# A change to a kernel

A Trainium2 kernel in raw Bass. Each change is traced through the code before it is run; then its result is given, and at the end why.

## The inputs

From the reference program:

~~~python
kernel_name = 'mk_vit_tower_cls_d1_tok_img256_r4_5b6f8b'
~~~

The reference program's inputs, by name, type and shape:

~~~text
x: float32 [64, 1, 112, 112]
cls_tok: float32 [1, 1, 64]
L0_tok_W: float32 [7, 64]
L0_tok_b: float32 [64]
L0_attn_qkv_w: float32 [192, 64]
L0_attn_qkv_b: float32 [192]
L0_attn_proj_w: float32 [64, 64]
L0_attn_proj_b: float32 [64]
L0_attn_logit_scale: float32 [8]
L0_attn_mlp1_w: float32 [96, 2]
L0_attn_mlp1_b: float32 [96]
L0_attn_mlp2_w: float32 [8, 96]
L0_attn_mlp2_b: float32 [8]
L0_ffn_Wq_pk: float32 [64, 512]
L0_ffn_pk_keys: float32 [2, 64, 8, 32]
L0_ffn_Wq: float32 [64, 512]
L0_ffn_keys_table: float32 [32768, 64]
L0_ffn_values_table: float32 [32768, 64]
L0_ffn_Wo: float32 [512, 64]
~~~

## The kernel

This version passes the check below. Parts that the changes do not touch are left out, as marked.

~~~python
from contextlib import ExitStack
import numpy as np
import concourse.bass as bass
# ... lines 4 to 9 stand in the diff
B, IMG, C = 64, 112, 64
GRID = 8
L = GRID * GRID + 1
H, HD = 8, 8
META = 96
NK, DK, TOPK = 64, 32, 16
NB = B
CH = NK * NK // 128
HK = NK // 2
QUADS = HK // 4
ORDER = [0, 2, 1, 3]
PASSES = [5, 7, 7, 7, 7, 7, 7, 7, 5, 5]
FIRST = [sum(PASSES[:p]) for p in range(len(PASSES))]
NMAX = max(PASSES)
TP = NMAX * L + 1
# ... lines 25 to 32 stand in the diff
R0 = 4
R1 = 3
NCAND = R0 * TOPK + (TOPK - R0) * R1
LOWEST = -3.0e38
MASKED = -1.0e30
EXP_CAP = 80.0
# ... lines 39 to 57 stand in the diff
    return sum(1 for start in TILE_START if start + TURN < g)
def fold_at(q, step):
    early, late = q - step - FOLD, q - step - FOLD_LATE
    if early % 2 == 0 and 0 <= early < 2 * FOLD_EARLY:
# ... lines 62 to 71 left out
def shape_constants():
    def resize(n):
        scale = n / GRID
# ... lines 75 to 95 left out
    causal = np.where(np.arange(L)[None, :] <= np.arange(L)[:, None], 0.0, MASKED)
    return {
        "filters": filters.T,
        "rel": rel,
        "spread": spread.reshape(128, QUADS * 128),
        "ident": np.eye(128),
# ... lines 102 to 107 stand in the diff
        def sb(name, shape, dt=F32):
            return ctx.enter_context(nc.sbuf_tensor(name, shape, dt))
        def sem(name):
            return ctx.enter_context(nc.semaphore(name))
        consts_in, spread_in = sem("consts_in"), sem("spread_in")
        tables_in = [sem(f"table{h}_in") for h in range(H)]
        set_mm, set_act, set_dve, set_pool = sem("set_mm"), sem("set_act"), sem("set_dve"), sem("set_pool")
        bias_put, bias_in = sem("bias_put"), sem("bias_in")
        fold_turned, fold_copied, fold_mm, fold_out = (
# ... lines 117 to 125 left out
        kx_ready, s_mm, s_add, s_red, s_sub = sem("kx_ready"), sem("s_mm"), sem("s_add"), sem("s_red"), sem("s_sub")
        s_exp, s_sum, s_inv = sem("s_exp"), sem("s_sum"), sem("s_inv")
        pt_mm, pt_out, o_mm, o_out = sem("pt_mm"), sem("pt_out"), sem("o_mm"), sem("o_out")
        ot_mm, ot_out, proj_mm, h2_ready = sem("ot_mm"), sem("ot_out"), sem("proj_mm"), sem("h2_ready")
        sc_mm, sc_out, best_ready, cand_ready = sem("sc_mm"), sem("sc_out"), sem("best_ready"), sem("cand_ready")
        top_ready, pool_link, shift_ready, sc_shifted = (
            sem("top_ready"), sem("pool_link"), sem("shift_ready"), sem("sc_shifted"))
        z_ready, rz_ready, rz_put, rz_in = sem("z_ready"), sem("rz_ready"), sem("rz_put"), sem("rz_in")
        hi_ready, lo_ready, st_mm, st_ready, st_copied = (
# ... lines 135 to 140 stand in the diff
            sem("s2_sum"), sem("s2_inv"), sem("p2_ready"), sem("pt2_mm"), sem("pt2_out"))
        v2_mm, v2_out, o2_mm, ffn_added = sem("v2_mm"), sem("v2_out"), sem("o2_mm"), sem("ffn_added")
        y_mm, y_out, y_stored = sem("y_mm"), sem("y_out"), sem("y_stored")
        table = sb("table", [128, H, CH, 128])
        spread = sb("spread", [128, QUADS * 128], F32R)
        spread_f = table[:, H - 1, 0:QUADS, :].rearrange("p c n -> p (c n)")
        ident = sb("ident", [128, 128])
# ... lines 148 to 152 left out
        head_of = sb("head_of", [128, 2 * H])
# ... lines 154 to 158 left out
        causal = sb("causal", [L, L])
        pk_q, pk_k = (table[0:DK, H - 2, 0:8, :].rearrange("p c n -> p (c n)").rearrange("p (g n) -> p g n", g=16),
                      table[0:DK, H - 2, 8:16, :].rearrange("p c n -> p (c n)").rearrange("p (g n) -> p g n", g=16))
        w_sim = sb("w_sim", [128, H, 2 * NK])
        w_fold = sb("w_fold", [128, H, 128])
        w_q2 = table[0:C, H - 2, 16:20, :].rearrange("p c n -> p (c n)")
        eps, mean = sb("eps", [128, 1]), sb("mean", [128, 1])
# ... lines 166 to 174 stand in the diff
        s2, pt2 = sb("s2", [L, NMAX * L + 1]), sb("pt2", [L, TP])
        y_sb, v2 = s2, sb("v2", [L, NMAX * C + 1])
        sc = sb("sc", [128, SCR, 2 * NK])
        best = sb("best", [128, 2, 2, TOPK])
        rest = sb("rest", [128, 2, NK])
        cand, cand_rest = sb("cand", [128, NCAND]), sb("cand_rest", [128, NCAND])
# ... lines 181 to 186 stand in the diff
        qk = sb("qk", [128, TP])
        vf = sb("vf", [L, NMAX, C])
        scratch = sb("scratch", [128, 4 * TP])
        image = scratch[0:IMG, 0:NMAX * IMG].rearrange("p (b x) -> p b x", b=NMAX)
        rows, maps = scratch[0:IMG, 784:1008], scratch[:, 1008:1064]
        sq = scratch[:, 0:TP]
        inv = scratch[0:L, 0:NMAX * 128].rearrange("p (b c) -> p b c", b=NMAX)
        expo, pt = (scratch[0:L, 0:2 * TP].rearrange("p (a n) -> p a n", a=2),
# ... lines 195 to 201 stand in the diff
        red = sb("red", [L, 2, 2, NMAX])
        ps = ctx.enter_context(nc.psum_tensor("ps", [128, 8, 512], F32))
        def bank(stage, p):
            return {"scores": 0, "weights": FR, "output": 1}[stage] if p == 0 else FR
        def tokens(p):
            return PASSES[p] * L
        def of_image(ap, b):
            return ap[:, b * L:(b + 1) * L]
# ... lines 210 to 216 left out
        consts_sp = [(filters[:, :], "filters"), (ident[:, :], "ident"), (mlp2[:, :], "mlp2"), (w_q2, "w_q2"),
                     (w_tok[:, :, :].rearrange("p j c -> p (j c)"), "w_tok"), (tok_b, "tok_b"),
                     (cls_tok, "cls_tok"), (center[C:128, 0:C], "center")]
# ... lines 220 to 226 stand in the diff
            def load_image(p):
                if p >= 1:
                    sp.wait_ge(ln_ready, 2 * p)
                sp.dma_start(image[:, 0:PASSES[p], :], x_v[:, FIRST[p]:FIRST[p] + PASSES[p], :]).then_inc(image_in, 16)
            def load_table(h):
                for x, (a, b) in enumerate([(0, 0), (0, 1), (1, 1), (1, 0)]):
                    for o in range(4):
                        first, c = NK * (o % 2) + HK * b, 16 * a + 8 * (o // 2)
                        sp.dma_start(table[HK * o:HK * o + HK, h, QUADS * x:QUADS * x + QUADS, :]
# ... lines 236 to 252 stand in the diff
                if k >= 1:
                    sp.wait_ge(st_copied, 64 * k)
                for x, fast, slow in [(1, 2, 0), (3, 0, 2)]:
                    sp.dma_start(st[0:C, k % 2, x, :].bitcast(F32), st[0:C, k % 2, fast, :].bitcast(F32))\
                        .then_inc(st_copied, 16)
                    sp.dma_start(st[C:128, k % 2, x, :].bitcast(F32), st[C:128, k % 2, slow, :].bitcast(F32))\
                        .then_inc(st_copied, 16)
# ... lines 260 to 269 left out
            for h in range(H - 2):
# ... lines 271 to 276 left out
                if h == 1:
                    sp.wait_ge(bias_put, 16)
                    rows = bias_dram[L - 1:L - 1 + L * BIAS_PITCH].rearrange("(l h j) -> l h j", l=L, h=H)
                    sp.dma_start(pos_bias[:, :, :], rows[:, :, 0:L]).then_inc(bias_in, 16)
            sp.wait_ge(consts_in, CONSTS)
            sp.wait_ge(spread_in, 16)
            sp.wait_ge(set_mm, 4)
            sp.wait_ge(set_dve, 2)
            for h in range(H - 2, H):
                load_table(h)
            for k in range(HEADS + 1):
# ... lines 288 to 307 stand in the diff
            pool.wait_ge(set_pool, 7)
            P.memset(w_fold[0:C, :, C:128], 0.0).then_inc(set_pool, 1)
            P.memset(center[0:C, :], 0.0).then_inc(set_pool, 1)
            P.memset(w_proj[0:C, 0:C], 0.0).then_inc(set_pool, 1)
            pool.wait_ge(set_pool, 10)
            P.memset(center[C:128, C:128], 0.0).then_inc(set_pool, 1)
            P.memset(w_proj[C:128, :], 0.0).then_inc(set_pool, 1)
# ... lines 315 to 320 left out
            def front(p, q):
                n, t, base = PASSES[p], tokens(p), H * p
                if q == NRM + 4:
                    pool.wait_ge(nrm_inv, p + 1)
                    P.tensor_copy(inv[:, 0:n, :].rearrange("p b (h d) -> p b h d", d=HD),
                                  by_image(nrm[:, 0:n * 2 * H], n).unsqueeze(3).to_broadcast([L, n, 2 * H, HD]))\
                        .then_inc(nrm_spread, 1)
# ... lines 328 to 336 stand in the diff
                    pool.wait_ge(s_red, base + j + 1)
                    e = by_image(expo[:, j % 2, 0:t], n)
                    P.tensor_tensor(e, e, red[:, j % 2, 0, 0:n].unsqueeze(2).to_broadcast([L, n, L]),
                                    ALU.subtract).then_inc(s_sub, 1)
            def candidates(n, tt):
                pool.wait_ge(best_ready, 6 * (n + 1))
                if n >= 1:
                    pool.wait_ge(top_ready, 5 * (n - 1) + 2)
                b0, b1 = best[0:tt, n % 2, 0, :], best[0:tt, n % 2, 1, :]
                P.tensor_tensor(cand[0:tt, 0:R0 * TOPK].rearrange("p (a b) -> p a b", a=R0),
                                b0[:, 0:R0].unsqueeze(2).to_broadcast([tt, R0, TOPK]),
                                b1.unsqueeze(1).to_broadcast([tt, R0, TOPK]), ALU.add)
                P.tensor_tensor(cand[0:tt, R0 * TOPK:NCAND].rearrange("p (a b) -> p a b", b=R1),
                                b0[:, R0:TOPK].unsqueeze(2).to_broadcast([tt, TOPK - R0, R1]),
                                b1[:, 0:R1].unsqueeze(1).to_broadcast([tt, TOPK - R0, R1]), ALU.add)\
                    .then_inc(cand_ready, 1)
            def threshold(n, tt):
                tp, sn = top[0:tt, n % SCR, :], stat[0:tt, n % SCR, :]
                pool.wait_ge(top_ready, 5 * (n + 1))
                P.tensor_scalar(sn[:, 1:2], tp[:, 15:16], tp[:, 16:17], -0.5, ALU.add, ALU.mult)
                P.tensor_scalar(sn[:, 0:1], sn[:, 0:1], ROUNDING, tp[:, 15:16], ALU.mult, ALU.subtract)\
                    .then_inc(pool_link, 1)
                pool.wait_ge(pool_link, 2 * n + 1)
                P.tensor_scalar(sn[:, 0:1], sn[:, 0:1], sn[:, 1:2], tp[:, 0:1], ALU.min, ALU.add)\
                    .then_inc(pool_link, 1)
                pool.wait_ge(pool_link, 2 * n + 2)
                P.tensor_scalar(sn[:, 1:2], sn[:, 0:1], EXP_CAP, tp[:, 0:1], ALU.min, ALU.subtract)\
                    .then_inc(shift_ready, 1)
                pool.wait_ge(shift_ready, n + 1)
                P.tensor_scalar(sc[0:tt, n % SCR, 0:NK], sc[0:tt, n % SCR, 0:NK], sn[:, 1:2], None, ALU.add)\
# ... lines 367 to 375 stand in the diff
                s = by_image(s2[:, 0:n * L], n)
                if u == 6:
                    pool.wait_ge(s2_red, a + 1)
                    P.tensor_tensor(s, s, red2[:, 0, 0:n].unsqueeze(2).to_broadcast([L, n, L]), ALU.subtract)\
                        .then_inc(s2_sub, 1)
                if u == 11:
# ... lines 382 to 397 stand in the diff
                    front(p, q)
        @block.tensor
        def _(pe):
            mm = nc.tensor.matmul
            tr = nc.tensor.transpose
            pe.wait_ge(consts_in, CONSTS)
            mm(ps[0:META, 0, 0:2 * L - 1], mlp1, rel, start=True, stop=True).then_inc(set_mm, 1)
# ... lines 405 to 436 left out
            def front(p, q):
                alone, n, t, base = p == 0, PASSES[p], tokens(p), H * p
# ... lines 439 to 479 left out
                if j is not None:
                    pe.wait_ge(kx_ready, base + j + 1)
                    if j >= 1:
# ... lines 483 to 489 stand in the diff
                    pe.wait_ge(s_exp, base + j + 1)
                    if j >= 1:
                        pe.wait_ge(pt_out, base + j)
# ... lines 493 to 514 left out
            def fold(q):
# ... lines 516 to 525 left out
                if g is not None:
                    h = g // (CH // 4)
                    pe.wait_ge(fold_copied, g + 1)
                    if g >= 2:
                        pe.wait_ge(fold_out, g - 1)
                    for i in range(4):
                        last = mm(ps[0:128, ACC + g % 2, i * 128:(i + 1) * 128], turned_keys[:, g % 2, i, :],
# ... lines 533 to 539 stand in the diff
                if k % H == 0:
                    pe.wait_ge(ln_ready, 2 * p + 2)
                if k % H == 2:
                    pe.wait_ge(xh_ready, p + 1)
                src = hx if k % H < 2 else xh
# ... lines 545 to 559 stand in the diff
                    pe.wait_ge(st_ready, TILE_BASE[k + 1])
                if g == FOLD_BANK[0]:
                    pe.wait_ge(fold_copied, GROUPS)
                if c == CH // 2:
# ... lines 564 to 570 stand in the diff
                k, c = g // CH, g % CH
                pe.wait_ge(w_ready, g + 1)
                if g == 0:
# ... lines 574 to 586 stand in the diff
                    if a % H == 0:
                        pe.wait_ge(xh_ready, a // H + 1)
                    for b in range(n):
                        last = mm(of_image(ps[0:L, AT, :], b), of_image(xh, b), of_image(kv, b), start=True, stop=True)
# ... lines 591 to 613 left out
            for g, k, u, p, q in slots():
# ... lines 615 to 617 left out
                    add_rows(g - 1)
                if tile_at(g, 0):
# ... lines 620 to 625 stand in the diff
                    front(p, q)
                if p == 0:
                    fold(q)
        @block.scalar
        def _(act):
            A = nc.scalar.activation
# ... lines 632 to 655 left out
            def front(p, q):
                n, t, base = PASSES[p], tokens(p), H * p
# ... lines 658 to 706 left out
            def scores(n, tt):
                act.wait_ge(sc_mm, n + 1)
                if n >= SCR:
                    act.wait_ge(st_mm, n - SCR + 1)
                A(sc[0:tt, n % SCR, :], ps[0:tt, TK, 0:128], ACT.Copy).then_inc(sc_out, 1)
            def partition_sum(n, tt):
                act.wait_ge(shift_ready, n + 1)
                A(cand_e[0:tt, :], top[0:tt, n % SCR, 0:TOPK], ACT.Exp, bias=stat[0:tt, n % SCR, 1:2],
# ... lines 715 to 726 stand in the diff
                A(st[:, k % 2, 0:4:2, t * tt:(t + 1) * tt],
                  ps[0:128, TK, 0:2 * tt].rearrange("p (x t) -> p x t", x=2), ACT.Copy).then_inc(st_ready, 1)
            def exp_unit(g):
                act.wait_ge(a_ready, g + 1)
                if g == 0:
# ... lines 732 to 738 stand in the diff
                if u == 7:
                    act.wait_ge(v2_mm, a + 1)
                    A(v2[:, 0:n * C], ps[0:L, AT, 0:n * C], ACT.Copy).then_inc(v2_out, 1)
                if u == 8:
                    act.wait_ge(s2_sub, a + 1)
                    A(s2[:, 0:n * L], s2[:, 0:n * L], ACT.Exp).then_inc(s2_exp, 1)
                if u == 14:
                    act.wait_ge(pt2_mm, a + 1)
                    A(pt2[:, 0:n * L], ps[0:L, AT, 0:n * L], ACT.Copy).then_inc(pt2_out, 1)
# ... lines 748 to 767 stand in the diff
                    front(p, q)
                if p == 0:
                    fold(q)
        @block.vector
        def _(dve):
            V = nc.vector
            dve.wait_ge(consts_in, CONSTS)
# ... lines 775 to 794 left out
            def front(p, q):
                n, t, base = PASSES[p], tokens(p), H * p
# ... lines 797 to 824 left out
                    V.tensor_tensor(by_image(expo[:, j % 2, 0:t], n), by_image(ps[0:L, bank("scores", p), 0:t], n),
                                    pos_bias[:, j, :].unsqueeze(1).to_broadcast([L, n, L]), ALU.add).then_inc(s_add, 1)
# ... lines 827 to 863 left out
            def best16(n, tt, step):
                if step == 1:
                    dve.wait_ge(sc_out, n + 1)
                    if n >= 2:
                        dve.wait_ge(cand_ready, n - 1)
                else:
                    dve.wait_ge(best_ready, 6 * n + 2 * (step - 1))
                for side in range(2):
                    s = sc[0:tt, n % SCR, side * NK:(side + 1) * NK]
                    top8 = best[0:tt, n % 2, side, 0:8]
                    if step == 1:
                        V.max(top8, s).then_inc(best_ready, 1)
                    if step == 2:
                        V.match_replace(rest[0:tt, side, :], top8, s, LOWEST).then_inc(best_ready, 1)
                    if step == 3:
                        V.max(best[0:tt, n % 2, side, 8:16], rest[0:tt, side, :]).then_inc(best_ready, 1)
            def top24(n, tt, step):
                if step == 0:
                    dve.wait_ge(cand_ready, n + 1)
                    if n >= SCR:
                        dve.wait_ge(st_mm, n - SCR + 1)
                    V.tensor_reduce(stat[0:tt, n % SCR, 0:1], best[0:tt, n % 2, :, :].rearrange("p s k -> p (s k)"),
                                    AX.X, ALU.max, apply_absolute_value=True)
                else:
                    dve.wait_ge(top_ready, 5 * n + step)
                i = step // 2
                src = cand[0:tt, :] if step < 2 else cand_rest[0:tt, :]
                if step % 2 == 0:
                    V.max(top[0:tt, n % SCR, 8 * i:8 * i + 8], src).then_inc(top_ready, 1)
                else:
# ... lines 894 to 907 stand in the diff
                dve.wait_ge(out_done, CH * (k + 1))
# ... lines 909 to 916 stand in the diff
                s = by_image(s2[:, 0:n * L], n)
                if u == 4:
# ... lines 919 to 921 left out
                    V.tensor_tensor(s, by_image(ps[0:L, AT, 0:n * L], n),
                                    causal[:, :].unsqueeze(1).to_broadcast([L, n, L]), ALU.add).then_inc(s2_add, 1)
# ... lines 924 to 926 left out
                if u == 9:
                    dve.wait_ge(s2_exp, a + 1)
                    V.tensor_reduce(red2[:, 1, 0:n], s, AX.X, ALU.add).then_inc(s2_sum, 1)
                if u == 10:
                    dve.wait_ge(s2_sum, a + 1)
                    V.reciprocal(red2[:, 1, 0:n], red2[:, 1, 0:n]).then_inc(s2_inv, 1)
                if u == 17:
                    dve.wait_ge(o2_mm, a + 1)
                    if a % H == 0:
# ... lines 936 to 941 stand in the diff
                if k >= 1 and u == 1:
                    take_sum(k - 1)
                if tile_at(g, ZINV):
                    invert_sum(*tile_at(g, ZINV))
# ... lines 946 to 956 stand in the diff
                    if u == 6:
                        if k >= 1:
                            dve.wait_ge(s2_mm, k)
                        V.tensor_copy(xh[0:C, 0:tokens(k // H)], xf[:, 0:tokens(k // H)]).then_inc(xh_ready, 1)
# ... lines 961 to 968 left out
def kernel(x, cls_tok, L0_tok_W, L0_tok_b, L0_attn_qkv_w, L0_attn_qkv_b, L0_attn_proj_w, L0_attn_proj_b,
# ... lines 970 to 977 left out
    for m, (row, column) in enumerate([(0, 0), (1, 0), (0, 1), (1, 1), (3, 2), (2, 3), (3, 3)]):
# ... lines 979 to 981 left out
    rows = np.concatenate([a["L0_ffn_keys_table"], a["L0_ffn_values_table"]], axis=1)
# ... lines 983 to 1008 left out
~~~

## The check

Each version is built for the chip and then run in the instruction-level simulator with its race detector on. The run must end, and the outputs must be finite and agree with the reference within bounds. A version can fail by a data race, a semaphore race, a deadlock, NaN or inf, wrong values, a read of memory that it has not written, or a refusal by the build. The simulator fills memory that was never written with NaN and refuses most reads of bytes that still belong to an earlier tile.

## Change 1, to the kernel above

~~~diff
--- before.py
+++ after.py
@@ -4,6 +4,7 @@
 from concourse import mybir
 F32 = mybir.dt.float32
 F32R = mybir.dt.float32r
+U32 = mybir.dt.uint32
 ALU = mybir.AluOpType
 ACT = mybir.ActivationFunctionType
 AX = mybir.AxisListType
@@ -25,8 +26,21 @@
 TILES = [-(-n * L // 128) for n in PASSES]
 TILE = [2 * -(-n * L // (2 * t)) for n, t in zip(PASSES, TILES)]
 HEADS = H * len(PASSES)
-TILE_BASE = [sum(TILES[j // H] for j in range(k)) for k in range(HEADS + 1)]
 UNITS = HEADS * CH
+PICKED = 128
+SPARSE = (1, 3, 5, 7)
+PICKS = [k for k in range(HEADS) if PASSES[k // H] == NMAX and k % H in SPARSE]
+KEPT = NMAX * L - PICKED
+SLOTS = 4
+def sparse(k):
+    return k in PICKS
+def dense(k):
+    return KEPT if sparse(k) else PASSES[k // H] * L
+def tiles(k):
+    return -(-KEPT // 128) if sparse(k) else TILES[k // H]
+def tile_rows(k):
+    return 2 * -(-KEPT // (2 * tiles(k))) if sparse(k) else TILE[k // H]
+TILE_BASE = [sum(tiles(j) for j in range(k)) for k in range(HEADS + 1)]
 NA, ACC, TK, AT, FR = 3, 3, 5, 6, 7
 FOLD_BANK = (2, AT)
 RING = 4
@@ -39,19 +53,27 @@
 ROUNDING = 2.0 ** -20
 EPS = 1e-5
 SCALE2 = float(C) ** -0.5
-CONSTS = 16 * 22
+CONSTS = 16 * 23
 BIAS_PITCH = H * (2 * L - 1)
-SCR = 5
-TILE_START = {CH * (k - 1) - 4 + 4 * t: (k, t) for k in range(HEADS) for t in range(TILES[k // H])}
+SCR = 4
+TILE_START = {CH * (k - 1) - 16 + 8 * (t + sparse(k)): (k, t) for k in range(HEADS) for t in range(tiles(k))}
+PICK_START = {CH * (k - 1) - 16: j for j, k in enumerate(PICKS)}
 OUT, BEST, CAND, TOP, SHIFT, ZSUM, HIGH, ZINV, LOW, TURN, TURNED = 1, (2, 3, 5), 6, 8, 13, 14, 15, 16, 16, 18, 19
 ROWS = 22
 MAPS, TOK, LN1 = ROWS + 3, ROWS + 6, ROWS + 10
 QK, VAL, NRM, ATT = LN1 + 11, LN1 + 14, LN1 + 17, LN1 + 28
-PERIOD = 17
+PERIOD = 16
+X_OUT, X_BEST, X_CAND, X_INDEX, X_WHERE, X_TOP = 1, 2, 7, 8, 9, 9
+X_NEG, X_WEIGHT, X_POS, X_ZINV, X_NORM, X_ROW, X_FOUND = 13, 14, 15, 16, 17, 17, 21
+X_GATHER, X_ADD, X_TURN, X_MOVE = 22, 30, 77, 78
 GROUPS = CH * H // 4
-FOLD, FOLD_EARLY, FOLD_LATE = ROWS, 48, 219
+FOLD, FOLD_EARLY, FOLD_LATE = ROWS, 45, 211
 def tile_at(g, step):
     return TILE_START.get(g - step)
+def pick_at(g, step):
+    return PICK_START.get(g - step)
+def picked(g, step):
+    return sum(1 for start in PICK_START if start + step < g)
 def scored(g):
     return sum(1 for start in TILE_START if start <= g)
 def turned(g):
@@ -102,6 +124,7 @@
         "head_of": np.kron(np.eye(2 * H), np.ones((HD, 1))),
         "center": np.eye(C) - 1.0 / C,
         "causal": causal,
+        "iota": np.tile(np.arange(NCAND), (128, 1)),
     }
 def build(nc, d):
     with ExitStack() as ctx:
@@ -135,6 +158,14 @@
             sem("hi_ready"), sem("lo_ready"), sem("st_mm"), sem("st_ready"), sem("st_copied"))
         a_ready, e_ready, w_ready, out_done, kv_ready = (
             sem("a_ready"), sem("e_ready"), sem("w_ready"), sem("out_done"), sem("kv_ready"))
+        x_mm, x_out, x_best, x_cand, x_index, x_where = (
+            sem("x_mm"), sem("x_out"), sem("x_best"), sem("x_cand"), sem("x_index"), sem("x_where"))
+        x_top, x_neg, x_weight, x_pos, x_zinv, x_norm = (
+            sem("x_top"), sem("x_neg"), sem("x_weight"), sem("x_pos"), sem("x_zinv"), sem("x_norm"))
+        x_row, x_found, x_add, x_turned, x_moved = (
+            sem("x_row"), sem("x_found"), sem("x_add"), sem("x_turned"), sem("x_moved"))
+        x_in = [sem(f"x_in{i}") for i in range(SLOTS)]
+        folded_put = [sem(f"folded_put{h}") for h in SPARSE]
         xh_ready, h_moved = sem("xh_ready"), sem("h_moved")
         s2_mm, s2_add, s2_red, s2_sub, s2_exp = sem("s2_mm"), sem("s2_add"), sem("s2_red"), sem("s2_sub"), sem("s2_exp")
         s2_sum, s2_inv, p2_ready, pt2_mm, pt2_out = (
@@ -166,9 +197,9 @@
         h_sb, xh = sb("h_sb", [C, TP]), sb("xh", [128, TP])
         wts = sb("wts", [128, RING, TP])
         kv = sb("kv", [128, TP])
-        rz_row = sb("rz_row", [128, 2, TP])
+        rz_row = sb("rz_row", [128, TP])
         st = sb("st", [128, 2, 4, TP], F32R)
-        parts = sb("parts", [128, 2, 4, 2, HK])
+        parts = sb("parts", [128, 4, 2, HK])
         rz = sb("rz", [128, 2, 4])
         rz_dram = nc.dram_tensor("rz_dram", (2, TP), F32, kind="Internal").ap()
         bias_dram = nc.dram_tensor("bias_dram", (L * (BIAS_PITCH + 1),), F32, kind="Internal").ap()
@@ -181,6 +212,14 @@
         top = sb("top", [128, SCR, 24])
         stat = sb("stat", [128, SCR, 4])
         cand_e = sb("cand_e", [128, TOPK])
+        iota = sb("iota", [128, NCAND])
+        x_sc, x_b, x_i = sb("x_sc", [128, 2 * NK]), sb("x_b", [128, 2, TOPK]), sb("x_i", [128, 2, TOPK], U32)
+        x_if, x_sum, x_at = sb("x_if", [128, 2, TOPK]), sb("x_sum", [128, NCAND]), sb("x_at", [128, NCAND])
+        x_t, x_p, x_pf = sb("x_t", [128, TOPK]), sb("x_p", [128, TOPK], U32), sb("x_pf", [128, TOPK])
+        x_rf, x_r, x_w = sb("x_rf", [128, TOPK]), sb("x_r", [128, TOPK], U32), sb("x_w", [128, TOPK])
+        x_stat = sb("x_stat", [128, 4])
+        x_rows, x_acc = sb("x_rows", [128, SLOTS, 128]), sb("x_acc", [128, 128])
+        folded = [nc.dram_tensor(f"folded{h}", (NK * NK, 128), F32, kind="Internal").ap() for h in SPARSE]
         red2 = sb("red2", [L, 2, NMAX])
         hx = sb("hx", [128, TP])
         xf, hf = hx[0:C, :], hx[C:128, :]
@@ -195,7 +234,7 @@
                     scratch[0:L, 2 * TP:4 * TP].rearrange("p (a n) -> p a n", a=2))
         turned_keys = wts[:, :, :].rearrange("p r t -> p (r t)")[:, 0:1024].rearrange("p (k c n) -> p k c n", k=2, c=4)
         hid, rel, mlp1 = (wts[0:META + 1, 0, 0:2 * L - 1], wts[0:3, 1, 0:2 * L - 1], wts[0:3, 2, 0:META])
-        kx = sb("kx", [128, 2, TP])
+        kx = sb("kx", [128, TP])
         nrm, o_tok = scratch[0:L, 1240:1352], sb("o_tok", [L, NMAX, C])
         bias_row = scratch[0:H, 1360:1360 + 2 * L - 1]
         std = sb("std", [L, NMAX])
@@ -220,7 +259,7 @@
         consts_act = [(rel, "rel"), (mlp1, "mlp1"), (pk_q, "pk_q"), (pk_k, "pk_k"), (w_qk[0:C, :], "w_qk"),
                       (b_qk[:, :], "b_qk"), (w_v[0:C, :], "w_v"), (b_v[:, :], "b_v"), (head_of[:, :], "head_of"),
                       (q_scale[:, :], "q_scale"), (w_proj[0:C, C:128], "w_proj"), (b_proj, "b_proj"),
-                      (causal[:, :], "causal")]
+                      (causal[:, :], "causal"), (iota[:, :], "iota")]
         block = ctx.enter_context(nc.Block())
         @block.sync
         def _(sp):
@@ -236,17 +275,27 @@
                                      .rearrange("p q n -> p (q n)"),
                                      d["table"][first:first + HK, h, c * 128:(c + QUADS) * 128])\
                             .then_inc(tables_in[h], 16)
+            def put_folded(i):
+                if i == 0:
+                    sp.wait_ge(fold_out, GROUPS)
+                rows = folded[i].rearrange("(m n) c -> m n c", m=NK)
+                for x, (a, b) in enumerate([(0, 0), (0, 1), (1, 1), (1, 0)]):
+                    for o in range(4):
+                        first = HK * a + 16 * (o // 2) + o % 2
+                        sp.dma_start(rows[HK * b:HK * b + HK, first:first + 2 * QUADS - 1:2, :],
+                                     table[HK * o:HK * o + HK, SPARSE[i], QUADS * x:QUADS * x + QUADS, :])\
+                            .then_inc(folded_put[i], 16)
             def bring_rz(k):
-                tt, nt = TILE[k // H], TILES[k // H]
+                tt, nt = tile_rows(k), tiles(k)
                 sp.wait_ge(rz_ready, TILE_BASE[k + 1])
                 if k >= 1:
                     sp.wait_ge(rz_in, 16 * k)
                 sp.dma_start(rz_dram[k % 2, 0:tt * nt].rearrange("(t p) -> p t", p=tt), rz[0:tt, k % 2, 0:nt],
                              allow_slow_non_contiguous=True).then_inc(rz_put, 16)
                 sp.wait_ge(rz_put, 16 * (k + 1))
-                if k >= 2:
-                    sp.wait_ge(kv_ready, k - 1)
-                sp.dma_start(rz_row[:, k % 2, 0:tt * nt], rz_dram[k % 2:k % 2 + 1, 0:tt * nt]
+                if k >= 1:
+                    sp.wait_ge(kv_ready, k)
+                sp.dma_start(rz_row[:, 0:tt * nt], rz_dram[k % 2:k % 2 + 1, 0:tt * nt]
                              .to_broadcast([128, tt * nt])).then_inc(rz_in, 16)
             def copy_turned(k):
                 sp.wait_ge(st_ready, TILE_BASE[k + 1])
@@ -288,20 +337,24 @@
                 if k % H == 0 and k < HEADS - H:
                     load_image(k // H + 1)
                 if k < HEADS:
+                    copy_turned(k)
                     bring_rz(k)
-                    copy_turned(k)
+                if 2 <= k < 2 + len(SPARSE):
+                    put_folded(k - 2)
                 if k % H == 0 and k >= H:
                     store(k // H - 1)
             sp.wait_ge(rz_in, 16 * HEADS)
             sp.wait_ge(st_copied, 64 * HEADS)
             sp.wait_ge(y_stored, 16 * len(PASSES))
+            for i in range(len(SPARSE)):
+                sp.wait_ge(folded_put[i], 16 * 16)
         @block.gpsimd
         def _(pool):
             P = nc.gpsimd
             P.memset(eps[:, :], EPS).then_inc(set_pool, 1)
             P.memset(xh[:, :], 0.0).then_inc(set_pool, 1)
             P.memset(hx[:, :], 0.0).then_inc(set_pool, 1)
-            P.memset(kx[:, :, :], 0.0).then_inc(set_pool, 1)
+            P.memset(kx[:, :], 0.0).then_inc(set_pool, 1)
             P.memset(s2[:, :], 0.0).then_inc(set_pool, 1)
             P.memset(v2[:, :], 0.0).then_inc(set_pool, 1)
             P.memset(mean[:, :], 1.0 / C).then_inc(set_pool, 1)
@@ -328,9 +381,9 @@
                 j = task_at(p, q, -2)
                 if j is not None:
                     pool.wait_ge(qk_unit, 2 * p + 2)
-                    if j >= 2:
-                        pool.wait_ge(s_mm, base + j - 1)
-                    P.tensor_scalar(kx[0:C, j % 2, 0:t], xf[:, 0:t], head_of[0:C, j:j + 1], None, ALU.mult)\
+                    if j >= 1:
+                        pool.wait_ge(s_mm, base + j)
+                    P.tensor_scalar(kx[0:C, 0:t], xf[:, 0:t], head_of[0:C, j:j + 1], None, ALU.mult)\
                         .then_inc(kx_ready, 1)
                 j = task_at(p, q, 3)
                 if j is not None:
@@ -367,9 +420,9 @@
                     .then_inc(sc_shifted, 1)
             def low_parts(n, tt):
                 pool.wait_ge(hi_ready, n + 1)
-                P.tensor_tensor(parts[0:tt, n % 2, :, 1, :].rearrange("p (k s) m -> p k s m", s=2),
+                P.tensor_tensor(parts[0:tt, :, 1, :].rearrange("p (k s) m -> p k s m", s=2),
                                 sc[0:tt, n % SCR, :].rearrange("p (s k m) -> p k s m", s=2, k=2),
-                                parts[0:tt, n % 2, :, 0, :].rearrange("p (k s) m -> p k s m", s=2), ALU.subtract)\
+                                parts[0:tt, :, 0, :].rearrange("p (k s) m -> p k s m", s=2), ALU.subtract)\
                     .then_inc(lo_ready, 1)
             def attend(a, u):
                 n = PASSES[a // H]
@@ -382,16 +435,58 @@
                     pool.wait_ge(s2_inv, a + 1)
                     P.tensor_tensor(s, s, red2[:, 1, 0:n].unsqueeze(2).to_broadcast([L, n, L]), ALU.mult)\
                         .then_inc(p2_ready, 1)
+            def pick(g):
+                j = pick_at(g, X_CAND)
+                if j is not None:
+                    pool.wait_ge(x_best, 10 * j + 8)
+                    if j >= 1:
+                        pool.wait_ge(x_row, TOPK * j)
+                    P.tensor_tensor(x_sum[:, 0:R0 * TOPK].rearrange("p (a b) -> p a b", a=R0),
+                                    x_b[:, 0, 0:R0].unsqueeze(2).to_broadcast([128, R0, TOPK]),
+                                    x_b[:, 1, :].unsqueeze(1).to_broadcast([128, R0, TOPK]), ALU.add)
+                    P.tensor_tensor(x_sum[:, R0 * TOPK:NCAND].rearrange("p (a b) -> p a b", b=R1),
+                                    x_b[:, 0, R0:TOPK].unsqueeze(2).to_broadcast([128, TOPK - R0, R1]),
+                                    x_b[:, 1, 0:R1].unsqueeze(1).to_broadcast([128, TOPK - R0, R1]), ALU.add)\
+                        .then_inc(x_cand, 1)
+                j = pick_at(g, X_WHERE)
+                if j is not None:
+                    pool.wait_ge(x_index, j + 1)
+                    P.tensor_tensor(x_at[:, 0:R0 * TOPK].rearrange("p (a b) -> p a b", a=R0),
+                                    x_if[:, 0, 0:R0].unsqueeze(2).to_broadcast([128, R0, TOPK]),
+                                    x_if[:, 1, :].unsqueeze(1).to_broadcast([128, R0, TOPK]), ALU.add)
+                    P.tensor_tensor(x_at[:, R0 * TOPK:NCAND].rearrange("p (a b) -> p a b", b=R1),
+                                    x_if[:, 0, R0:TOPK].unsqueeze(2).to_broadcast([128, TOPK - R0, R1]),
+                                    x_if[:, 1, 0:R1].unsqueeze(1).to_broadcast([128, TOPK - R0, R1]), ALU.add)\
+                        .then_inc(x_where, 1)
+                j = pick_at(g, X_NEG)
+                if j is not None:
+                    pool.wait_ge(x_top, 5 * j + 1)
+                    P.tensor_scalar(x_stat[:, 0:1], x_t[:, 0:1], -1.0, None, ALU.mult).then_inc(x_neg, 1)
+                for r in range(TOPK):
+                    j = pick_at(g, X_GATHER + 3 * r)
+                    if j is not None:
+                        i = SPARSE.index(PICKS[j] % H)
+                        if r % 4 == 0:
+                            pool.wait_ge(x_found, 4 * j + r // 4 + 1)
+                        if r == 0:
+                            pool.wait_ge(folded_put[i], 16 * 16)
+                        if TOPK * j + r >= SLOTS:
+                            pool.wait_ge(x_add, TOPK * j + r - SLOTS + 1)
+                        nc.gpsimd.indirect_dma_start(
+                            out=x_rows[:, r % SLOTS, :], out_offset=None, in_=folded[i],
+                            in_offset=bass.IndirectOffsetOnAxis(ap=x_r[:, r:r + 1], axis=0))\
+                            .then_inc(x_in[r % SLOTS], 16)
             for g, k, u, p, q in slots():
                 if tile_at(g, LOW):
                     h, t = tile_at(g, LOW)
-                    low_parts(TILE_BASE[h] + t, TILE[h // H])
+                    low_parts(TILE_BASE[h] + t, tile_rows(h))
                 if tile_at(g, CAND):
                     h, t = tile_at(g, CAND)
-                    candidates(TILE_BASE[h] + t, TILE[h // H])
+                    candidates(TILE_BASE[h] + t, tile_rows(h))
                 if tile_at(g, SHIFT):
                     h, t = tile_at(g, SHIFT)
-                    threshold(TILE_BASE[h] + t, TILE[h // H])
+                    threshold(TILE_BASE[h] + t, tile_rows(h))
+                pick(g)
                 if k >= 1:
                     attend(k - 1, u)
                 if p < len(PASSES):
@@ -483,7 +578,7 @@
                         pe.wait_ge(s_add if alone else o_out, base + j)
                     for b in range(n):
                         last = mm(of_image(ps[0:L, bank("scores", p), :], b), of_image(qk, b),
-                                  of_image(kx[:, j % 2, :], b), start=True, stop=True)
+                                  of_image(kx, b), start=True, stop=True)
                     last.then_inc(s_mm, 1)
                 j = task_at(p, q, 8)
                 if j is not None:
@@ -533,7 +628,9 @@
                                   w_fold[:, h, :], start=True, stop=True)
                     last.then_inc(fold_mm, 1)
             def scores(g, k, t):
-                p, tt, n = k // H, TILE[k // H], TILE_BASE[k] + t
+                p, tt, n = k // H, tile_rows(k), TILE_BASE[k] + t
+                pe.wait_ge(x_out, picked(g, 0))
+                pe.wait_ge(x_moved, picked(g, X_TURN))
                 if n >= 1:
                     pe.wait_ge(sc_out, n)
                 pe.wait_ge(st_ready, turned(g))
@@ -545,15 +642,34 @@
                 mm(ps[0:tt, TK, 0:128], src[:, t * tt:(t + 1) * tt], w_sim[:, k % H, :],
                    start=True, stop=True).then_inc(sc_mm, 1)
             def turn_scores(g, k, t):
-                tt, n = TILE[k // H], TILE_BASE[k] + t
+                tt, n = tile_rows(k), TILE_BASE[k] + t
+                pe.wait_ge(x_out, picked(g, 0))
+                pe.wait_ge(x_moved, picked(g, X_TURN))
                 pe.wait_ge(lo_ready, n + 1)
                 pe.wait_ge(sc_out, scored(g))
                 pe.wait_ge(st_ready, n)
                 for x in range(2):
                     last = tr(ps[0:128, TK, x * tt:(x + 1) * tt],
-                              parts[0:tt, n % 2, 2 * x:2 * x + 2, :, :].rearrange("p k l m -> p (k l m)"),
+                              parts[0:tt, 2 * x:2 * x + 2, :, :].rearrange("p k l m -> p (k l m)"),
                               ident[0:tt, 0:tt])
                 last.then_inc(st_mm, 1)
+            def pick(g):
+                j = pick_at(g, 0)
+                if j is not None:
+                    k = PICKS[j]
+                    pe.wait_ge(sc_out, scored(g))
+                    pe.wait_ge(st_ready, turned(g + 1))
+                    pe.wait_ge(x_moved, picked(g, X_TURN))
+                    src = hx if k % H < 2 else xh
+                    mm(ps[0:128, TK, 256:384], src[:, KEPT:KEPT + PICKED], w_sim[:, k % H, :],
+                       start=True, stop=True).then_inc(x_mm, 1)
+                j = pick_at(g, X_TURN)
+                if j is not None:
+                    pe.wait_ge(x_add, TOPK * (j + 1))
+                    pe.wait_ge(sc_out, scored(g))
+                    pe.wait_ge(st_ready, turned(g + 1))
+                    pe.wait_ge(x_out, picked(g, 0))
+                    tr(ps[0:128, TK, 384:512], x_acc[:, :], ident[:, :]).then_inc(x_turned, 1)
             def spread_scores(g):
                 k, c = g // CH, g % CH
                 if c == 0:
@@ -564,7 +680,7 @@
                     pe.wait_ge(st_copied, 64 * (k + 1))
                 if g >= NA:
                     pe.wait_ge(w_ready, g - NA + 1)
-                t, q = tokens(k // H) + 1, c % QUADS
+                t, q = dense(k) + 1, c % QUADS
                 mm(ps[0:128, g % NA, 0:t], spread[:, q * 128:(q + 1) * 128], st[:, k % 2, ORDER[c // QUADS], 0:t],
                    start=True, stop=True).then_inc(a_ready, 1)
             def add_rows(g):
@@ -574,13 +690,15 @@
                     pe.wait_ge(fold_out, GROUPS)
                 if c == 0 and k >= 2:
                     pe.wait_ge(kv_ready, k - 1)
-                t, i = tokens(k // H), QUADS * ORDER[c // QUADS] + c % QUADS
+                t, i = dense(k), QUADS * ORDER[c // QUADS] + c % QUADS
                 mm(ps[0:128, ACC + k % 2, 0:t], table[:, k % H, i, :], wts[:, g % RING, 0:t],
                    start=(c == 0), stop=(c == CH - 1)).then_inc(out_done, 1)
             def attend(a, u):
                 n = PASSES[a // H]
                 if u == 3:
                     pe.wait_ge(kv_ready, a + 1)
+                    if sparse(a):
+                        pe.wait_ge(x_moved, PICKS.index(a) + 1)
                     pe.wait_ge(ffn_added, a)
                     if a % H == 0 and a >= H:
                         pe.wait_ge(y_out, a // H)
@@ -620,6 +738,7 @@
                     scores(g, *tile_at(g, 0))
                 if tile_at(g, TURN):
                     turn_scores(g, *tile_at(g, TURN))
+                pick(g)
                 if k >= 1:
                     attend(k - 1, u)
                 if p < len(PASSES):
@@ -715,12 +834,12 @@
                   accum_out=stat[0:tt, n % SCR, 2:3]).then_inc(z_ready, 1)
             def high_parts(n, tt):
                 act.wait_ge(sc_shifted, n + 1)
-                if n >= 2:
-                    act.wait_ge(st_mm, n - 1)
-                A(parts[0:tt, n % 2, :, 0, :].rearrange("p (k s) m -> p k s m", s=2).bitcast(F32R),
+                if n >= 1:
+                    act.wait_ge(st_mm, n)
+                A(parts[0:tt, :, 0, :].rearrange("p (k s) m -> p k s m", s=2).bitcast(F32R),
                   sc[0:tt, n % SCR, :].rearrange("p (s k m) -> p k s m", s=2, k=2), ACT.Copy).then_inc(hi_ready, 1)
             def turned_scores(k, t):
-                n, tt = TILE_BASE[k] + t, TILE[k // H]
+                n, tt = TILE_BASE[k] + t, tile_rows(k)
                 act.wait_ge(st_mm, n + 1)
                 if k >= 2 and t == 0:
                     act.wait_ge(kv_ready, k - 1)
@@ -732,7 +851,7 @@
                     act.wait_ge(fold_mm, GROUPS)
                 if g >= RING:
                     act.wait_ge(out_done, g - RING + 1)
-                t = tokens(g // (H * CH))
+                t = dense(g // CH)
                 A(wts[:, g % RING, 0:t], ps[0:128, g % NA, 0:t], ACT.Exp).then_inc(e_ready, 1)
             def attend(a, u):
                 n = PASSES[a // H]
@@ -748,20 +867,59 @@
                 if u == 20 and a % H == H - 1:
                     act.wait_ge(y_mm, a // H + 1)
                     A(y_sb[:, 0:n * C], ps[0:L, AT, 0:n * C], ACT.Copy).then_inc(y_out, 1)
+            def pick(g):
+                j = pick_at(g, X_OUT)
+                if j is not None:
+                    act.wait_ge(x_mm, j + 1)
+                    A(x_sc[:, :], ps[0:128, TK, 256:384], ACT.Copy).then_inc(x_out, 1)
+                j = pick_at(g, X_INDEX)
+                if j is not None:
+                    act.wait_ge(x_best, 10 * (j + 1))
+                    if j >= 1:
+                        act.wait_ge(x_where, j)
+                    A(x_if[:, 0, :], x_i[:, 0, :], ACT.Copy, scale=float(NK))
+                    A(x_if[:, 1, :], x_i[:, 1, :], ACT.Copy).then_inc(x_index, 1)
+                j = pick_at(g, X_WEIGHT)
+                if j is not None:
+                    act.wait_ge(x_neg, j + 1)
+                    act.wait_ge(x_top, 5 * j + 3)
+                    if j >= 1:
+                        act.wait_ge(x_add, TOPK * j)
+                    A(x_w[:, :], x_t[:, :], ACT.Exp, bias=x_stat[:, 0:1], accum_out=x_stat[:, 1:2])\
+                        .then_inc(x_weight, 1)
+                j = pick_at(g, X_POS)
+                if j is not None:
+                    act.wait_ge(x_top, 5 * (j + 1))
+                    if j >= 1:
+                        act.wait_ge(x_row, TOPK * j)
+                    A(x_pf[:, :], x_p[:, :], ACT.Copy).then_inc(x_pos, 1)
+                for b in range(4):
+                    j = pick_at(g, X_FOUND + 4 * b)
+                    if j is not None:
+                        act.wait_ge(x_row, TOPK * j + 4 * b + 4)
+                        if j >= 1 and b == 0:
+                            act.wait_ge(x_add, TOPK * j)
+                        A(x_r[:, 4 * b:4 * b + 4], x_rf[:, 4 * b:4 * b + 4], ACT.Copy).then_inc(x_found, 1)
+                j = pick_at(g, X_MOVE)
+                if j is not None:
+                    act.wait_ge(x_turned, j + 1)
+                    act.wait_ge(v2_mm, PICKS[j])
+                    A(kv[:, KEPT:KEPT + PICKED], ps[0:128, TK, 384:512], ACT.Copy).then_inc(x_moved, 1)
             for g, k, u, p, q in slots():
                 if 0 <= g < UNITS:
                     exp_unit(g)
                 if tile_at(g, OUT):
                     h, t = tile_at(g, OUT)
-                    scores(TILE_BASE[h] + t, TILE[h // H])
+                    scores(TILE_BASE[h] + t, tile_rows(h))
                 if tile_at(g, ZSUM):
                     h, t = tile_at(g, ZSUM)
-                    partition_sum(TILE_BASE[h] + t, TILE[h // H])
+                    partition_sum(TILE_BASE[h] + t, tile_rows(h))
                 if tile_at(g, HIGH):
                     h, t = tile_at(g, HIGH)
-                    high_parts(TILE_BASE[h] + t, TILE[h // H])
+                    high_parts(TILE_BASE[h] + t, tile_rows(h))
                 if tile_at(g, TURNED):
                     turned_scores(*tile_at(g, TURNED))
+                pick(g)
                 if k >= 1:
                     attend(k - 1, u)
                 if p < len(PASSES):
@@ -894,14 +1052,14 @@
                     V.match_replace(cand_rest[0:tt, :], top[0:tt, n % SCR, 8 * i:8 * i + 8], src, LOWEST)\
                         .then_inc(top_ready, 1)
             def invert_sum(k, t):
-                n, tt = TILE_BASE[k] + t, TILE[k // H]
+                n, tt = TILE_BASE[k] + t, tile_rows(k)
                 dve.wait_ge(z_ready, n + 1)
                 if k >= 2 and t == 0:
                     dve.wait_ge(rz_put, 16 * (k - 1))
                 V.reciprocal(rz[0:tt, k % 2, t:t + 1], stat[0:tt, n % SCR, 2:3]).then_inc(rz_ready, 1)
             def mask_unit(g):
                 dve.wait_ge(e_ready, g + 1)
-                t = tokens(g // (H * CH))
+                t = dense(g // CH)
                 V.scalar_tensor_tensor(out=wts[:, g % RING, 0:t], in0=ps[0:128, g % NA, 0:t], scalar=0.0,
                                        in1=wts[:, g % RING, 0:t], op0=ALU.is_ge, op1=ALU.mult).then_inc(w_ready, 1)
             def take_sum(k):
@@ -909,8 +1067,8 @@
                 dve.wait_ge(rz_in, 16 * (k + 1))
                 if k >= 1:
                     dve.wait_ge(v2_mm, k)
-                t = tokens(k // H)
-                V.tensor_tensor(kv[:, 0:t], ps[0:128, ACC + k % 2, 0:t], rz_row[:, k % 2, 0:t], ALU.mult)\
+                t = dense(k)
+                V.tensor_tensor(kv[:, 0:t], ps[0:128, ACC + k % 2, 0:t], rz_row[:, 0:t], ALU.mult)\
                     .then_inc(kv_ready, 1)
             def attend(a, u):
                 n = PASSES[a // H]
@@ -936,6 +1094,87 @@
                         dve.wait_ge(h_moved, a // H + 1)
                     V.tensor_tensor(h_sb[:, 0:n * L], ps[0:C, AT, 0:n * L], h_sb[:, 0:n * L], ALU.add)\
                         .then_inc(ffn_added, 1)
+            def pick(g):
+                for r in range(TOPK):
+                    j = pick_at(g, X_ADD + 3 * r)
+                    if j is not None:
+                        if r == 0:
+                            dve.wait_ge(x_norm, j + 1)
+                            if j >= 1:
+                                dve.wait_ge(x_turned, j)
+                        else:
+                            dve.wait_ge(x_add, TOPK * j + r)
+                        dve.wait_ge(x_in[r % SLOTS], 16 * (TOPK // SLOTS * j + r // SLOTS + 1))
+                        row, w = x_rows[:, r % SLOTS, :], x_w[:, r:r + 1]
+                        if r == 0:
+                            V.tensor_scalar(x_acc[:, :], row, w, None, ALU.mult).then_inc(x_add, 1)
+                        else:
+                            V.scalar_tensor_tensor(out=x_acc[:, :], in0=row, scalar=w, in1=x_acc[:, :],
+                                                   op0=ALU.mult, op1=ALU.add).then_inc(x_add, 1)
+                for r in range(TOPK):
+                    j = pick_at(g, X_ROW + r)
+                    if j is not None:
+                        if r == 0:
+                            dve.wait_ge(x_pos, j + 1)
+                            dve.wait_ge(x_where, j + 1)
+                            if j >= 1:
+                                dve.wait_ge(x_found, 4 * j)
+                        else:
+                            dve.wait_ge(x_row, TOPK * j + r)
+                        V.scalar_tensor_tensor(out=x_sum[:, :], in0=iota[:, :], scalar=x_pf[:, r:r + 1], in1=x_at[:, :],
+                                               op0=ALU.is_equal, op1=ALU.mult, accum_out=x_rf[:, r:r + 1])\
+                            .then_inc(x_row, 1)
+                j = pick_at(g, X_NORM)
+                if j is not None:
+                    dve.wait_ge(x_zinv, j + 1)
+                    V.tensor_scalar(x_w[:, :], x_w[:, :], x_stat[:, 2:3], None, ALU.mult).then_inc(x_norm, 1)
+                j = pick_at(g, X_ZINV)
+                if j is not None:
+                    dve.wait_ge(x_weight, j + 1)
+                    V.reciprocal(x_stat[:, 2:3], x_stat[:, 1:2]).then_inc(x_zinv, 1)
+                for step in reversed(range(5)):
+                    j = pick_at(g, X_TOP + step)
+                    if j is not None:
+                        if step == 0:
+                            dve.wait_ge(x_cand, j + 1)
+                            if j >= 1:
+                                dve.wait_ge(x_weight, j)
+                                dve.wait_ge(x_pos, j)
+                        else:
+                            dve.wait_ge(x_top, 5 * j + step)
+                        if step == 0:
+                            V.max(x_t[:, 0:8], x_sum[:, :]).then_inc(x_top, 1)
+                        if step == 1:
+                            V.match_replace(cand_rest[:, :], x_t[:, 0:8], x_sum[:, :], LOWEST).then_inc(x_top, 1)
+                        if step == 2:
+                            V.max(x_t[:, 8:16], cand_rest[:, :]).then_inc(x_top, 1)
+                        if step == 3:
+                            V.max_index(x_p[:, 0:8], x_t[:, 0:8], x_sum[:, :]).then_inc(x_top, 1)
+                        if step == 4:
+                            V.max_index(x_p[:, 8:16], x_t[:, 8:16], cand_rest[:, :]).then_inc(x_top, 1)
+                for step in reversed(range(5)):
+                    j = pick_at(g, X_BEST + step)
+                    if j is not None:
+                        if step == 0:
+                            dve.wait_ge(x_out, j + 1)
+                            if j >= 1:
+                                dve.wait_ge(x_cand, j)
+                                dve.wait_ge(x_index, j)
+                        else:
+                            dve.wait_ge(x_best, 10 * j + 2 * step)
+                        for side in range(2):
+                            s = x_sc[:, side * NK:(side + 1) * NK]
+                            first, second = x_b[:, side, 0:8], x_b[:, side, 8:16]
+                            if step == 0:
+                                V.max(first, s).then_inc(x_best, 1)
+                            if step == 1:
+                                V.match_replace(rest[:, side, :], first, s, LOWEST).then_inc(x_best, 1)
+                            if step == 2:
+                                V.max_index(x_i[:, side, 0:8], first, s).then_inc(x_best, 1)
+                            if step == 3:
+                                V.max(second, rest[:, side, :]).then_inc(x_best, 1)
+                            if step == 4:
+                                V.max_index(x_i[:, side, 8:16], second, rest[:, side, :]).then_inc(x_best, 1)
             for g, k, u, p, q in slots():
                 if 0 <= g < UNITS:
                     mask_unit(g)
@@ -946,11 +1185,12 @@
                 for step in reversed(range(5)):
                     if tile_at(g, TOP + step):
                         h, t = tile_at(g, TOP + step)
-                        top24(TILE_BASE[h] + t, TILE[h // H], step)
+                        top24(TILE_BASE[h] + t, tile_rows(h), step)
                 for step in (1, 2, 3):
                     if tile_at(g, BEST[step - 1]):
                         h, t = tile_at(g, BEST[step - 1])
-                        best16(TILE_BASE[h] + t, TILE[h // H], step)
+                        best16(TILE_BASE[h] + t, tile_rows(h), step)
+                pick(g)
                 if k >= 1:
                     attend(k - 1, u)
                 if 0 <= k < HEADS and k % H == 0:
~~~

### Trace

**Step 1. Hunks, in order.**
- Constants: `U32`; `PICKED=128`, `SPARSE`, `PICKS`, `KEPT`; per-head `dense`, `tiles`, `tile_rows`; `TILE_BASE` rebuilt.
- Schedule: `CONSTS` 23, `SCR` 4, tile starts every 8 slots, `PERIOD` 16, fold times, `X_*` offsets, `picked`.
- `iota` constant; semaphores `x_*`, `x_in[4]`, `folded_put[4]`.
- Buffers: `rz_row`, `parts`, `kx` single; new `x_*` tiles; `folded` in DRAM.
- SP: `put_folded`, `bring_rz` after `copy_turned`, final waits.
- Pool: single `kx` and `parts`, `pick` with indirect gathers.
- PE: `pick` in bank `TK`, extra waits, widths from `dense`.
- ACT: single `parts`, `pick`, write of `kv[:, KEPT:]`.
- DVE: single `rz_row`, `dense`, `pick` sharing `rest` and `cand_rest`.

**Step 2. Shapes.** NMAX*L = 455, so `KEPT` = 327. A sparse head has 3 tiles of 2*ceil(327/6) = 110 rows, covering 330 columns. Spread reads `dense+1` = 328, inside 330. A dense seven-image head has 4*114 = 456 columns, read to 456; five images give 3*110 = 330, read to 326. Picked columns 327:455 fit `TP` = 456. `CH` = 32.

**Step 3. Space.** NCAND = 64+36 = 100. Added bytes: 400+512+128+128+128+400+400+384+16+2048+512 = 5056. Removed: `rz_row` 1824, `kx` 1824, `parts` 1024, `SCR` slot 512+96+16 = 5296. SBUF use falls. There is one extra constant load, and `CONSTS` adds one 16.

**Step 4. Does a pick window meet a tile's use of `rest`?** Dense tiles start at 0, 8, 16, 24 of a 32-slot period; sparse heads put the pick at 0 and tiles at 8, 16, 24. Pick writes `rest` at +3 and reads at +5, +6. The previous tile reads at -3; the next writes at +11. Those separate. The pick write waits `x_best >= 10*j+2`, raised by a DVE instruction queued behind the earlier reader. VectorE is strict FIFO, as the Trainium skill's PSUM page says, and waiting on that completion covers the reader. In the other direction the tile's write waits `best_ready`, raised after the pick's reads.

**Step 5. `cand_rest`?** Tiles hold it from +9 to +12 of their start. The previous tile (start -8) ends at +4; pick holds +10 to +13; the tile at +8 writes at +17. Every dependent DVE step waits for its predecessor (`5*j+step`), so the same-engine read-after-write hazard is covered.

**Step 6. Bank `TK`.** Turned scores take columns below 228; picks take 256:384 and 384:512. ACT reads while PE writes would collide anywhere in the bank. A previous tile's turn falls at pick start +2 and waits `x_out, picked(g, 0)`, which includes that pick. The pick matmul waits `sc_out, scored(g)`, `st_ready, turned(g+1)` and `x_moved`. The transpose at +77 waits all three kinds too. Later scores and turns wait `x_moved, picked(g, X_TURN)`. These are single start matmuls, so cleared `has_written` bits harm no sum here.

**Step 7. Is single `parts` safe?** `high_parts(n)` waits `st_mm, n`. The prior turn is at -8+18 = +10, the write at +15. `low_parts` waits `hi_ready`, the turn waits `lo_ready`. No cycle. `SCR` = 4: the tile four earlier started at least 32 slots before and is turned at +18.

**Step 8. `kx` and `rz_row`.** `kx` writes wait `s_mm >= base+j`, all previous readers. `rz_row` for k waits `kv_ready >= k`, the previous `take_sum`. Does SP block itself? `take_sum(k-1)` needs `rz_in` for k-1, issued in the previous SP trip. The st copies for k precede the wait, and those for k+1 need only `take_sum(k-1)`, at 32k+1. ACT's first turned copy moves to 32(k-1)+3, still after `take_sum(k-2)` at 32(k-1)+1.

**Step 9. Picking, first and later trips.** Pool forms sums after `x_best 10*j+8`; step 4 writes only `x_i`. ACT converts indices after `10*(j+1)`. Old `x_sum` and `x_at` readers are covered by `x_row, TOPK*j`; old `x_if` by `x_where`; `x_b` by `x_cand` and `x_index`; `x_i` by `x_index`; `x_p`, `x_t` by `x_pos` and `x_weight`; `x_pf` by `x_row`. `x_stat[:,0:1]` is rewritten after `x_top 5*j+1`, itself behind `x_weight, j`. `x_sc` is rewritten after ACT saw the previous `x_best 10*j`.

**Step 10. Gathers.** r=0 at +22 needs `x_found` from +21. Slot reuse at r=4 waits `x_add >= 16*j+1`; that add runs at +30, the gather at +34. Last r=15: gather +67, add +75. DVE waits `16*(4*j+r//4+1)` on its own slot semaphore, and only one gather per slot is open, as the DMA page asks. The `x_r` rewrite waits `x_add 16*j`; `x_w` likewise. For j=27 the pattern is unchanged.

**Step 11. Does the row number match the folded table?** `load_table` puts n = 32b+i on partitions and m = 32a+16(o//2)+2q+o%2 on the chunk axis. In `st`, copy x=1 gives side 0 half 1 and side 1 half 0, matching (a,b) = (0,1): b is side 0, a is side 1. `put_folded` writes DRAM row (32b+i)*64+m, so side0*64+side1. ACT scales side 0 by 64. They agree. `fold_out, GROUPS` precedes the reads of the table, and each gather group waits `folded_put` 256.

**Step 12. `kv`.** `x_moved` writes 327:455 at 32k+30 after `v2_mm, k`; `take_sum(k)` writes 0:327. PE `attend` at u=3 waits both `kv_ready` and `x_moved`. Disjoint columns, so the two writers do not meet. The chain DVE 75, PE 77, ACT 78 is forward in slots.

**Step 13. Operands.** No Pool instruction touches PSUM; the indirect DMA is on Pool; `x_p` and `x_i` are 32-bit; the DVE accumulator and max-index forms stay in SBUF, starting at partition 0. Candidate coverage holds, since (5)(4) = 20 > 16.

**Step 14. Unseen parts.** `slots`, `task_at`, front offsets and the conversion of `iota` to float are left out. k=0 now starts at -48 rather than -36 while `PERIOD` shortens the front by 8, so an order problem there cannot be excluded.

**Step 15. Weighing.** No printed line gives a fault. The riskiest new access is the shared `TK` bank, closed by `pe.wait_ge(x_out, picked(g, 0))` together with the `x_moved` wait. Next would be a hang from the shifted front schedule. The forecast is a pass.

Verdict before the run: it passes the check (chance of passing: 75 in 100).

### Result

The version passed the check.

## Why change 1 passed

A near version failed with a data race:

~~~text
RaceCondition: Single-core race (core 0)
WRITE(x_sum) without proper synchronization with prior op WRITE(x_sum) which is DVE instruction #867, but this WRITE is only synchronized with DVE instructions through #866.
[cut]
~~~

From that version to this one:

~~~diff
--- before.py
+++ after.py
@@ -1120,4 +1120,6 @@
                             if j >= 1:
                                 dve.wait_ge(x_found, 4 * j)
+                        else:
+                            dve.wait_ge(x_row, TOPK * j + r)
                         V.scalar_tensor_tensor(out=x_sum[:, :], in0=iota[:, :], scalar=x_pf[:, r:r + 1], in1=x_at[:, :],
                                                op0=ALU.is_equal, op1=ALU.mult, accum_out=x_rf[:, r:r + 1])\
~~~

The easiest place to break is the row search in the vector block's `pick`. All sixteen calls per pick write the same throwaway output, `out=x_sum[:, :]`; the useful result is `accum_out=x_rf[:, r:r + 1]`. They sit one slot apart (`X_ROW + r`), and consecutive calls have no shared operand that is read after being written, only the repeated write of `x_sum`. What orders call r behind call r-1 is `dve.wait_ge(x_row, TOPK * j + r)`, met by the `.then_inc(x_row, 1)` of the call before.

The near version lacks exactly that `else` branch. Its message reports WRITE(`x_sum`) against a prior WRITE(`x_sum`), DVE instruction #867, while synchronization reaches only #866. Only these calls write `x_sum` on DVE, so the pair is two of them, likely neighbours in r.

The deciding rule comes from the message: program order on VectorE does not count as synchronization for two writes of the same bytes. The Trainium skill's VectorE page warns of same-engine read-after-write.

The other edges of `x_sum` are held by `pool.wait_ge(x_row, TOPK * j)` before Pool refills it, by `dve.wait_ge(x_cand, j + 1)` before VectorE reads it, and by `x_pos`, awaited at r = 0 and chained behind the last `max_index`. Whether the discarded writes would disturb a chip was not run, and the simulator pass does not settle it.

The trace in hindsight. The forecast was right. Steps 6 and 8 say more than the code. Step 6 has the transpose at +77 wait "all three kinds too", but `pick` waits there on `sc_out`, `st_ready` and `x_out`, not on `x_moved`. Step 8 says that `kx` writes wait `s_mm >= base+j`, but that wait stands under `if j >= 1`; at j = 0 of a later pass the printed wait is `qk_unit`. Neither changes the forecast. Step 9 comes nearest to the deciding place: it closes the old readers of `x_sum` with `x_row, TOPK*j`, but never considers the sixteen writes of `x_sum` inside one pick, or quotes the wait that orders them. Step 15 ranks the shared `TK` bank as the riskiest new access; the near run points at `x_sum` instead. Step 14 rested on left-out lines, and its "shortens the front by 8" is a wrong guess: it is 7, and the first pass, which k=0 needs, is not shortened. The pass settles its open doubt about a start at -48 for the simulator.

To carry over. When a loop of accumulator instructions shares one discarded main output, check that each write of that output waits on the completion of the one before, even on the same engine and even though nobody reads it.
